# A change to a kernel

A Trainium2 kernel in Tile for eight cores. Each change is traced through the code before it is run; then its result is given, and at the end why.

## The inputs

From the reference program:

~~~python
kernel_name = 'mk_perceiver_d1_seqx_r4_c0166e'
~~~

The reference program's inputs, by name, type and shape, before any split over the cores:

~~~text
x: bfloat16 [8, 64, 256]
ctx_768: bfloat16 [8, 1601, 192]
L0_xattn_Wq: bfloat16 [256, 1024]
L0_xattn_Wk: bfloat16 [192, 1024]
L0_xattn_Wv: bfloat16 [192, 1024]
L0_xattn_Wo: bfloat16 [1024, 256]
L0_xattn_bo: bfloat16 [256]
L0_attn_norm_w: bfloat16 [256]
L0_attn_x_proj_w: bfloat16 [144, 256]
L0_attn_dt_proj_w: bfloat16 [256, 16]
L0_attn_dt_proj_b: bfloat16 [256]
L0_attn_A_log: bfloat16 [256, 64]
L0_attn_D: bfloat16 [256]
L0_attn_out_proj_w: bfloat16 [256, 256]
L0_ffn_weight: bfloat16 [256, 256]
L0_ffn_bias: bfloat16 [256]
~~~

## The kernel

This version passes the check below.

~~~python
import math
from concourse import mybir
BF = mybir.dt.bfloat16
F = mybir.dt.float32
I32 = mybir.dt.int32
ACT = mybir.ActivationFunctionType
OP = mybir.AluOpType
AX = mybir.AxisListType
KT = 13
LAST = 1601 - 12 * 128
nq = 32
PLAN = {"start": "ABA", "un": "CW", "pu": "B", "uta": "C", "pot": "ABA", "ot": "CB", "p1": "CABw", "sq": "C",
        "pv": "W", "f": "AA", "xrd": "BC", "pdt": "BCW", "az": "ABW", "dt": "l", "puu": "W", "u": "raCbc"}
PW = 416
C0 = 16
def input_shard_spec():
    b = ("core_a", "core_b", "hbm")
    return {"x": (b, None, None), "ctx_768": (b, None, None)}
def kernel(tc, ins, outs):
    nc = tc.nc
    V, S, G, T = nc.vector, nc.scalar, nc.gpsimd, nc.tensor
    out = outs[0]
    sb_cm = tc.sbuf_pool(name="sb", bufs=1)
    sb = sb_cm.__enter__()
    ps_cm = tc.psum_pool(name="ps", bufs=1)
    ps = ps_cm.__enter__()
    tiles = {}
    def tl(shape, dt, name):
        if name not in tiles:
            tiles[name] = sb.tile(shape, dt, name=name)
        return tiles[name]
    def pt(shape, dt, name, tag="gen", bufs=3):
        return ps.tile(shape, dt, name=name, tag=tag, bufs=bufs)
    S.preload_act_table_set("natural_log_exp_and_others")
    x_in = tl([65, 256], BF, "x_in")
    ctx = tl([128, 6, PW], BF, "ctx")
    ctxl = tl([LAST, 200], BF, "ctxl")
    wq = tl([128, 2, 1024], BF, "wq")
    wk = tl([96, 2, 1024], BF, "wk")
    wv = tl([96, 2, 1024], BF, "wv")
    wo = tl([128, 8, 256], BF, "wo")
    nw = tl([128, 2], BF, "nw")
    xpd = tl([16, 256], BF, "xpd")
    xbc = tl([128, 256], BF, "xbc")
    dtw = tl([128, 2, 16], BF, "dtw")
    dtb = tl([128, 256], BF, "dtb")
    alog = tl([128, 2, 64], BF, "alog")
    dD = tl([128, 2], BF, "dD")
    opw = tl([128, 2, 256], BF, "opw")
    fw = tl([128, 2, 256], BF, "fw")
    fb = tl([1, 256], BF, "fb")
    idf = tl([128, 128], F, "idf")
    V.memset(idf[:], 0.0)
    G.affine_select(out=idf[:], in_=idf[:], compare_op=OP.not_equal, fill=1.0, base=0,
                    pattern=[[-1, 128]], channel_multiplier=1)
    idb = tl([128, 128], BF, "idb")
    G.tensor_copy(idb[:], idf[:])
    zeros = tl([128, 512], BF, "zeros")
    V.memset(zeros[:], 0.0)
    eps = tl([128, 3], F, "eps")
    V.memset(eps[:, 2:3], -math.log(7.5))
    V.memset(eps[:, 0:1], 1e-5)
    V.memset(eps[:, 1:2], 1e-11)
    V.memset(ctx[:, :, C0 - 1:C0], 1.0)
    V.memset(ctx[:, :, C0 + 384:C0 + 385], 1.0)
    V.memset(ctxl[:, 0:1], 1.0)
    ones1 = tl([1, 64], BF, "ones1")
    V.memset(ones1[:], 1.0)
    onec = tl([128, 1], F, "onec")
    V.memset(onec[:], 1.0)
    V.memset(dtb[:], 0.0)
    ones = tl([128, nq], BF, "ones")
    V.memset(ones[:], 1.0)
    idx = tl([65, 64], BF, "idx")
    V.memset(idx[64:65], 1.0)
    G.tensor_copy(idx[0:64], idf[0:64, 0:64])
    meanb = tl([128, 128], BF, "meanb")
    V.memset(meanb[:], 1.0 / 256)
    def row(nm):
        return ins[nm][:].rearrange("(o d) -> o d", o=1)
    cx = ins["ctx_768"]
    main = cx[0, 0:1536, :].rearrange("(p t) c -> p (t c)", p=128)
    D = nc.sync.dma_start
    D(out=x_in[0:64], in_=ins["x"][0, :, :])
    D(out=wk[:], in_=ins["L0_xattn_Wk"][:, :].rearrange("(k p) f -> p k f", p=96))
    D(out=wq[:], in_=ins["L0_xattn_Wq"][:, :].rearrange("(k p) f -> p k f", p=128))
    for i in range(2):
        D(out=ctx[:, 3 * i:3 * i + 3, C0:C0 + 384],
          in_=main[:, 1152 * i:1152 * i + 1152].rearrange("p (t c) -> p t c", c=384))
    D(out=ctxl[:, 1:193], in_=cx[0, 1536:1601, :])
    D(out=xpd[:], in_=ins["L0_attn_x_proj_w"][0:16, :])
    D(out=xbc[:], in_=ins["L0_attn_x_proj_w"][16:144, :])
    D(out=dtw[:], in_=ins["L0_attn_dt_proj_w"][:, :].rearrange("(k p) r -> p k r", p=128))
    D(out=opw[:], in_=ins["L0_attn_out_proj_w"][:, :].rearrange("(k p) d -> p k d", p=128))
    with nc.allow_non_contiguous_dma(reason="small vectors"):
        D(out=nw[:], in_=ins["L0_attn_norm_w"][:].rearrange("(k p) -> p k", p=128))
        D(out=dD[:], in_=ins["L0_attn_D"][:].rearrange("(k p) -> p k", p=128))
    D(out=wv[:], in_=ins["L0_xattn_Wv"][:, :].rearrange("(k p) f -> p k f", p=96))
    D(out=wo[:], in_=ins["L0_xattn_Wo"][:, :].rearrange("(k p) d -> p k d", p=128))
    D(out=x_in[64:65], in_=row("L0_xattn_bo"))
    D(out=dtb[0:1], in_=row("L0_attn_dt_proj_b"))
    D(out=alog[:], in_=ins["L0_attn_A_log"][:, :].rearrange("(k p) n -> p k n", p=128))
    D(out=fw[:], in_=ins["L0_ffn_weight"][:, :].rearrange("(k p) d -> p k d", p=128))
    D(out=fb[:], in_=row("L0_ffn_bias"))
    def ctx_rows(kt, n, aug):
        if kt == 12:
            return ctxl[0:n, 0:193] if aug else ctxl[0:n, 1:193]
        o = C0 + 192 * (kt % 2)
        if not aug:
            return ctx[0:n, kt // 2, o:o + 192]
        return ctx[0:n, kt // 2, o - 1:o + 192] if kt % 2 == 0 else ctx[0:n, kt // 2, o:o + 193]
    def rows_of(kt):
        return 128 if kt < 12 else LAST
    order = tc.manual_schedule(engines={mybir.EngineType.PE})
    order.__enter__()
    st1 = tl([64, 6], F, "st1")
    V.bn_stats(st1[:], x_in[0:64])
    mv1 = tl([64, 2], F, "mv1")
    V.bn_aggr(mv1[:], st1[:])
    rs1 = tl([64, 1], F, "rs1")
    S.activation(rs1[:], mv1[:, 1:2], ACT.Ln, bias=eps[0:64, 0:1])
    S.activation(rs1[:], rs1[:], ACT.Exp, scale=-0.5)
    xn1 = tl([64, 256], BF, "xn1")
    V.tensor_scalar(xn1[:], x_in[0:64], mv1[:, 0:1], rs1[:], op0=OP.subtract, op1=OP.mult)
    warm = pt([128, 512], F, "warm")
    for _ in range(6):
        T.matmul(warm[:], lhsT=zeros[:, 0:128], rhs=zeros[:], start=True, stop=True)
    px = pt([128, 2, 64], BF, "px")
    for k in range(2):
        T.transpose(px[:, k, :], xn1[:, k * 128:(k + 1) * 128], idb[0:64, 0:64])
    xn1T = tl([128, 2, 64], BF, "xn1T")
    V.tensor_copy(xn1T[:], px[:])
    wkT = tl([128, 8, 192], BF, "wkT")
    for g in range(2):
        pw = pt([128, 4, 192], BF, "pw")
        for i in range(4):
            hp = 4 * g + i
            for k in range(2):
                T.transpose(pw[:, i, k * 96:(k + 1) * 96], wk[:, k, hp * 128:(hp + 1) * 128], idb[0:96, 0:96])
        (S.copy if g else V.tensor_copy)(wkT[:, 4 * g:4 * g + 4, :], pw[:])
    qT = tl([128, 8, 64], BF, "qT")
    for g in range(2):
        pq = pt([128, 4, 64], F, "pq")
        for i in range(4):
            hp = 4 * g + i
            for k in range(2):
                T.matmul(pq[:, i, :], lhsT=wq[:, k, hp * 128:(hp + 1) * 128], rhs=xn1T[:, k, :],
                         start=(i == 0 and k == 0), stop=(k == 1), skip_group_check=True)
        (V.tensor_copy if g else S.copy)(qT[:, 4 * g:4 * g + 4], pq[:])
    ctxT = tl([96, 2, KT * 128], BF, "ctxT")
    def ctx_transpose(k0, k1):
        pc = pt([96, 2, 4, 128], BF, "pc")
        for kt in range(k0, k1):
            n = rows_of(kt)
            for k in range(2):
                T.transpose(pc[:, k, kt - k0, 0:n], ctx_rows(kt, n, False)[:, k * 96:(k + 1) * 96], idb[0:n, 0:n])
        for k in range(2):
            for lo, hi, w in ((k0, min(k1, 12), 128), (max(k0, 12), k1, LAST)):
                if lo < hi:
                    src = pc[:, k, lo - k0:hi - k0, 0:w]
                    dst = ctxT[:, k, lo * 128:lo * 128 + (hi - lo) * w].rearrange("p (a b) -> p a b", b=w)
                    V.tensor_copy(dst, src)
    ctx_transpose(0, 4)
    qt = [tl([96, 2, 2, 8, nq], BF, "qt%d" % i) for i in range(2)]
    later = []
    for k in range(2):
        for h2 in range(2):
            pqt = pt([96, 8, 64], F, "pqt", tag="u", bufs=2) if k else pt([96, 8, 64], F, "pqt")
            r = slice(h2 * 64, h2 * 64 + 64)
            for hp in range(8):
                T.matmul(pqt[:, hp, :], lhsT=wkT[r, hp, k * 96:(k + 1) * 96], rhs=qT[r, hp, :],
                         start=(hp == 0), stop=True, skip_group_check=True)
            (V.tensor_copy if h2 else S.copy)(qt[0][:, k, h2], pqt[:, :, 0:nq])
            later.append((qt[1][:, k, h2], pqt[:, :, nq:2 * nq]))
    def prep_scan_weights():
        nwf = tl([128, 2], F, "nwf")
        G.tensor_copy(nwf[:], nw[:])
        xbcT = tl([128, 2, 192], BF, "xbcT")
        pp = pt([128, 2, 128], BF, "pp")
        for k in range(2):
            T.transpose(pp[:, k, :], xbc[:, k * 128:(k + 1) * 128], idb[:])
        for k in range(2):
            V.tensor_scalar(xbcT[:, k, 0:128], pp[:, k, :], nwf[:, k:k + 1], None, op0=OP.mult)
            G.tensor_copy(xbcT[:, k, 128:192], xbcT[:, k, 64:128])
        yield
        dtwT = tl([16, 256], BF, "dtwT")
        pd = pt([16, 2, 128], BF, "pd")
        for k in range(2):
            T.transpose(pd[:, k, :], dtw[:, k, :], idb[:])
        V.tensor_copy(dtwT[:], pd[:].rearrange("p k d -> p (k d)"))
        yield
        yield
        opwT = tl([128, 2, 256], BF, "opwT")
        po = pt([128, 2, 256], BF, "po")
        for k in range(2):
            for o in range(2):
                T.transpose(po[:, k, o * 128:(o + 1) * 128], opw[:, o, k * 128:(k + 1) * 128], idb[:])
        dDf = tl([128, 2], F, "dDf")
        G.tensor_copy(dDf[:], dD[:])
        for k in range(2):
            V.tensor_scalar(opwT[:, k, :], po[:, k, :], dDf[:, k:k + 1], None, op0=OP.mult)
        opwp = tl([128, 2, 2, 128], BF, "opwp")
        for o in range(2):
            for h in range(2):
                for f in range(2):
                    src = opw[:, o, f * 128:f * 128 + 128].rearrange("p (r h w j) -> p h w r j", r=4, h=2, w=2)[:, h]
                    G.tensor_copy(opwp[:, o, h, f * 64:f * 64 + 64].rearrange("p (w r j) -> p w r j", w=2, r=4), src)
        yield
        yield
        wdl = tl([128, 2, 256], BF, "wdl")
        pl = pt([128, 2, 256], F, "pl")
        for k in range(2):
            T.matmul(pl[:, k, :], lhsT=xpd[:, k * 128:(k + 1) * 128], rhs=dtwT[:], start=True, stop=True,
                     skip_group_check=True)
        for k in range(2):
            V.tensor_scalar(wdl[:, k, :], pl[:, k, :], nwf[:, k:k + 1], None, op0=OP.mult)
        yield
        yield
        opwS = tl([128, 2, 256], BF, "opwS")
        pn = pt([128, 2, 256], BF, "pn")
        for k in range(2):
            for o in range(2):
                T.transpose(pn[:, k, o * 128:(o + 1) * 128], opwp[:, o, k, :], idb[:])
        V.tensor_copy(opwS[:], pn[:])
        sel = tl([128, 2, 2, 4, 8], BF, "sel")
        for c in range(2):
            G.tensor_copy(sel[:, :, c], idf[:].rearrange("p (g x h t) -> p x h g t", x=2, h=2, t=8)[:, 0])
        expA = tl([128, 2, 64], BF, "expA")
        S.activation(expA[:], alog[:], ACT.Exp)
        m16 = tl([128, 16], BF, "m16")
        m8 = tl([128, 8], BF, "m8")
        mrh = tl([128, 8], BF, "mrh")
        mg = tl([128, 8], F, "mg")
        with nc.allow_low_precision(reason="zeros and ones"):
            V.tensor_reduce(m16[:], idf[:].rearrange("p (g j) -> p j g", g=8), axis=AX.X, op=OP.add)
            V.tensor_reduce(m8[:], idf[:].rearrange("p (g j) -> p j g", g=16), axis=AX.X, op=OP.add)
            V.tensor_reduce(mrh[:], idf[:].rearrange("p (g j) -> p g j", g=8), axis=AX.X, op=OP.add)
        V.tensor_reduce(mg[:], idf[:].rearrange("p (h g j) -> p g h j", h=2, g=8), axis=AX.XY, op=OP.add)
        mk1 = tl([128, 16, 34], BF, "mk1")
        mk2 = tl([128, 8, 32], BF, "mk2")
        G.tensor_copy(mk1[:], m16[:].unsqueeze(2).to_broadcast([128, 16, 34]))
        G.tensor_copy(mk2[:], m8[:].unsqueeze(2).to_broadcast([128, 8, 32]))
        expAm = tl([128, 2, 8, 64], BF, "expAm")
        for f in range(2):
            G.tensor_tensor(expAm[:, f], expA[:, f].unsqueeze(1).to_broadcast([128, 8, 64]),
                            mrh[:].unsqueeze(2).to_broadcast([128, 8, 64]), op=OP.mult)
        for i in range(2):
            G.memset(tl([128, 4, 128], BF, "lb%d" % i)[:], 0.0)
            G.memset(tl([128, 4, 153], BF, "cbd%d" % i)[:], 0.0)
            G.memset(tl([128, 128], BF, "u%d" % i)[:], 0.0)
            G.memset(tl([128, 2, 2, 64], BF, "uT%d" % i)[:], 0.0)
            G.memset(tl([128, 2, 2, 64], BF, "xrD%d" % i)[:], 0.0)
            G.memset(tl([128, 2, 34], BF, "dtr%d" % i)[:], 1e36)
    def quantize(src, p, nb, dst, tag):
        am = tl([p, nb], F, "am" + tag)
        V.tensor_reduce(am[:], src, axis=AX.X, op=OP.max, apply_absolute_value=True)
        sc = tl([p, nb], F, "sc" + tag)
        V.tensor_scalar(sc[:], am[:], 1.0 / 7.5, 1e-30, op0=OP.mult, op1=OP.max)
        rc = tl([p, nb], F, "rc" + tag)
        V.reciprocal(rc[:], sc[:])
        v = tl([p, nb, 32], F, "v" + tag)
        V.tensor_tensor(v[:], src, rc[:].unsqueeze(2).to_broadcast([p, nb, 32]), op=OP.mult)
        to_grid(v, p, nb, sc, dst, tag)
    def to_grid(v, p, nb, sc, dst, tag):
        m = tl([p, nb, 32], F, "m" + tag)
        V.tensor_scalar(m[:].bitcast(I32), v[:].bitcast(I32), 0x7F800000, None, op0=OP.bitwise_and)
        V.tensor_scalar(m[:], m[:], 1.0, 1.5 * 2.0 ** 20, op0=OP.max, op1=OP.mult)
        V.scalar_tensor_tensor(v[:], v[:], -(2.0 ** -20), m[:], op0=OP.add, op1=OP.add)
        V.tensor_tensor(v[:], v[:], m[:], op=OP.subtract)
        V.tensor_tensor(dst, v[:], sc[:].unsqueeze(2).to_broadcast([p, nb, 32]), op=OP.mult)
    def prep_centred():
        woc = tl([128, 8, 256], BF, "woc")
        wom = tl([128, 8], F, "wom")
        for g in range(4):
            w = slice(2 * g, 2 * g + 2)
            V.tensor_reduce(wom[:, w], wo[:, w, :], axis=AX.X, op=OP.add)
            V.tensor_scalar(wom[:, w], wom[:, w], 1.0 / 256, None, op0=OP.mult)
            G.tensor_tensor(woc[:, w, :], wo[:, w, :], wom[:, w].unsqueeze(2).to_broadcast([128, 2, 256]),
                            op=OP.subtract)
        xc = tl([65, 2, 256], BF, "xc")
        xcf = tl([65, 256], F, "xcf")
        xm = tl([65, 1], F, "xm")
        V.tensor_reduce(xm[:], x_in[:], axis=AX.X, op=OP.add)
        V.scalar_tensor_tensor(xcf[:], xm[:].to_broadcast([65, 256]), -1.0 / 256, x_in[:], op0=OP.mult, op1=OP.add)
        G.tensor_copy(xc[:, 0], xcf[:])
        G.tensor_tensor(xc[:, 1], xcf[:], xc[:, 0], op=OP.subtract)
    def prep_ffn_weights():
        wd = tl([128, 2, 256], BF, "wd")
        quantize(fw[:].rearrange("p k (b e) -> p (k b) e", e=32), 128, 16,
                 wd[:].rearrange("p k (b e) -> p (k b) e", e=32), "w")
        prep_centred()
        for _ in range(9):
            yield
        wdT = tl([128, 2, 256], BF, "wdT")
        po = pt([128, 2, 256], BF, "po")
        for k in range(2):
            for o in range(2):
                T.transpose(po[:, k, o * 128:(o + 1) * 128], wd[:, o, k * 128:(k + 1) * 128], idb[:])
        V.tensor_copy(wdT[:], po[:])
    den = tl([128, 8], F, "den")
    def run(work):
        for _ in work:
            pass
    def new_u():
        return [pt([128, 2, 256], F, "U", tag="u", bufs=2) for _ in range(2)]
    def ucol(kt):
        return slice(1, 194) if kt % 2 else slice(0, 193)
    def attend(i, work=None, first=0, drain=True):
        U = new_u()
        p, work = {}, work or iter(())
        drop = 0 if drain else 1
        def scores(kt):
            n = rows_of(kt)
            if i == 0 and kt == 0:
                for dst, src in later:
                    V.tensor_copy(dst, src)
            if i == 0 and kt in (2, 4, 7):
                ctx_transpose(*{2: (4, 6), 4: (6, 10), 7: (10, 13)}[kt])
            s = pt([128, 512], F, "s", tag="s", bufs=3)
            for k in range(2):
                T.matmul(s[0:n, :], lhsT=ctxT[:, k, kt * 128:kt * 128 + n],
                         rhs=qt[i][:, k].rearrange("p a b q -> p (a b q)"), start=(k == 0), stop=(k == 1))
            p[kt] = sb.tile([128, 512], BF, name="p", bufs=4)
            S.activation(p[kt][0:n, :], s[0:n, :], ACT.Exp, scale=0.125)
        for kt in range(-2, KT):
            if kt + 2 < KT:
                scores(kt + 2)
            if kt < 0:
                continue
            if first <= kt < KT - drop:
                next(work, None)
            n = rows_of(kt)
            for j in range(4):
                T.matmul(U[j // 2][:, j % 2, ucol(kt)], lhsT=p[kt][0:n, j * 128:(j + 1) * 128],
                         rhs=ctx_rows(kt, n, True), start=(kt == 0 and j % 2 == 0), stop=(kt == KT - 1),
                         skip_group_check=True)
            if first <= kt < KT - drop:
                next(work, None)
        if drain:
            run(work)
        return U
    def attend_max(i):
        U = new_u()
        for j in range(4):
            qcols = qt[i][:].rearrange("p k a b q -> p k (a b q)")
            mx = tl([128, 4], F, "rowmax")
            sp = []
            for b in range(4):
                w = min(512, 1601 - 512 * b)
                s = pt([128, 512], F, "smax", tag="gen" if b < 3 else "s", bufs=3)
                for k in range(2):
                    T.matmul(s[:, 0:w], lhsT=qcols[:, k, j * 128:(j + 1) * 128],
                             rhs=ctxT[:, k, 512 * b:512 * b + w], start=(k == 0), stop=(k == 1))
                V.tensor_reduce(mx[:, b:b + 1], s[:, 0:w], axis=AX.X, op=OP.max)
                sp.append(s)
            nm = tl([128, 1], F, "nm")
            V.tensor_reduce(nm[:], mx[:], axis=AX.X, op=OP.max)
            V.tensor_scalar(nm[:], nm[:], -0.125, None, op0=OP.mult)
            pr = tl([128, 1601], BF, "pr")
            for b in range(4):
                w = min(512, 1601 - 512 * b)
                S.activation(pr[:, 512 * b:512 * b + w], sp[b][:, 0:w], ACT.Exp, bias=nm[:], scale=0.125)
            for kt in range(KT):
                n = rows_of(kt)
                pp = pt([128, 128], BF, "pp", tag="s", bufs=3)
                T.transpose(pp[0:n, :], pr[:, kt * 128:kt * 128 + n], idb[:])
                p = tl([128, 128], BF, "pT%d" % (kt % 2))
                V.tensor_copy(p[0:n, :], pp[0:n, :])
                T.matmul(U[j // 2][:, j % 2, ucol(kt)], lhsT=p[0:n, :], rhs=ctx_rows(kt, n, True),
                         start=(kt == 0 and j % 2 == 0), stop=(kt == KT - 1), skip_group_check=True)
        return U
    x1T = tl([128, 2, 2, 2, 64], BF, "x1T")
    lnT = tl([128, 2, 2, 64], BF, "lnT")
    yx = tl([128, 2, 2, 64], BF, "yx")
    mean = tl([128, 128], F, "mean")
    V.memset(mean[:], 1.0 / 256)
    def finish_attention(i, U):
        rows = slice(i * nq, (i + 1) * nq)
        rden = tl([128, 4], F, "rden%d" % i)
        un = [tl([128, 2, 192], BF, "un%d%d" % (i, b)) for b in range(2)]
        for b in range(2):
            dd = den[:, i * 4 + 2 * b:i * 4 + 2 * b + 2]
            V.tensor_reduce(dd, U[b][:, :, 0:194:193], axis=AX.X, op=OP.add)
            V.reciprocal(rden[:, 2 * b:2 * b + 2], dd)
        for jj in range(2):
            V.tensor_scalar(un[0][:, jj, :], U[0][:, jj, 1:193], rden[:, jj:jj + 1], None, op0=OP.mult)
            S.activation(un[1][:, jj, :], U[1][:, jj, 1:193], ACT.Copy, scale=rden[:, 2 + jj:3 + jj])
        yield
        yield "un"
        uT = tl([96, 2, 16, nq], BF, "uTa%d" % i)
        pu = [pt([96, 4, 128], BF, "pu") for _ in range(2)]
        for k in range(2):
            for j in range(4):
                T.transpose(pu[k][:, j, :], un[j // 2][:, j % 2, k * 96:(k + 1) * 96], idb[:])
        yield "pu"
        for k in range(2):
            V.tensor_copy(uT[:, k].rearrange("p h q -> p (h q)"),
                                                   pu[k][:].rearrange("p a b -> p (a b)"))
        yield "uta"
        yield
        yield
        poT = pt([128, 8, nq], F, "poT")
        for k in range(2):
            for hp in range(8):
                for h2 in range(2):
                    h = 2 * hp + h2
                    T.matmul(poT[h2 * 64:h2 * 64 + 64, hp, :], lhsT=wv[:, k, h * 64:(h + 1) * 64],
                             rhs=uT[:, k, h2 * 8 + hp, :], start=(k == 0 and hp == 0), stop=(k == 1),
                             skip_group_check=True)
        oT = tl([128, 8, nq], BF, "oT%d" % i)
        (S.copy if i else V.tensor_copy)(oT[:], poT[:])
        yield "pot"
        yield
        yield
        woc, xc = tiles["woc"], tiles["xc"]
        pc = pt([128, 2, nq], F, "pc")
        for k in range(2):
            for j in range(2):
                T.matmul(pc[:, k, :], lhsT=xc[:, j, k * 128:k * 128 + 128], rhs=idx[:, rows],
                         start=(k + j == 0), stop=False, skip_group_check=True)
        yield "ot"
        for k in range(2):
            for hp in range(8):
                T.matmul(pc[:, k, :], lhsT=woc[:, hp, k * 128:k * 128 + 128], rhs=oT[:, hp, :],
                         start=False, stop=(hp == 7), skip_group_check=True)
        tiles["p1"] = pc, oT
    def rows_out(i, oT):
        rows = slice(i * nq, (i + 1) * nq)
        n = str(i)
        p1 = pt([128, 2, nq], F, "p1")
        for k in range(2):
            T.matmul(p1[:, k, :], lhsT=x_in[:, k * 128:k * 128 + 128], rhs=idx[:, rows],
                     start=(k == 0), stop=False, skip_group_check=True)
        for k in range(2):
            for hp in range(8):
                T.matmul(p1[:, k, :], lhsT=wo[:, hp, k * 128:k * 128 + 128], rhs=oT[:, hp, :],
                         start=False, stop=(hp == 7), skip_group_check=True)
        xs = tl([128, 2, nq], F, "xs" + n)
        S.copy(xs[:], p1[:])
        G.tensor_copy(x1T[:, 0, :, :, rows], xs[:].unsqueeze(2).to_broadcast([128, 2, 2, nq]))
        G.tensor_tensor(x1T[:, 1, :, :, rows], xs[:].unsqueeze(2).to_broadcast([128, 2, 2, nq]),
                        x1T[:, 0, :, :, rows], op=OP.subtract)
    def scan_front(i, p1):
        rows = slice(i * nq, (i + 1) * nq)
        n = str(i)
        pc, oT = p1
        sq = tl([128, 2, nq], BF, "sq" + n)
        S.activation(sq[:], pc[:], ACT.Square)
        c = tl([128, 2, nq], F, "cen" + n)
        S.copy(c[:], pc[:])
        yield "p1"
        yield
        if i == 0:
            rows_out(i, oT)
        yield "sq"
        pv = pt([128, nq], F, "pv")
        for k in range(2):
            T.matmul(pv[:], lhsT=meanb[:], rhs=sq[:, k], start=(k == 0), stop=(k == 1))
        yield "pv"
        f2 = tl([128, nq], F, "f2" + n)
        S.activation(f2[:], pv[:], ACT.Ln, bias=eps[:, 1:2], scale=1.0 + 1e-6)
        S.activation(f2[:], f2[:], ACT.Exp, scale=-0.5)
        f1 = tl([128, nq], F, "f1" + n)
        S.activation(f1[:], pv[:], ACT.Ln, bias=eps[:, 0:1])
        S.activation(f1[:], f1[:], ACT.Exp, scale=-0.5)
        yield
        yield "f"
        xrD = tiles["xrD" + n]
        xrT = xrD[:, :, 0, 0:nq]
        V.tensor_tensor(xrD[:, :, :, 0:nq], c[:].unsqueeze(2).to_broadcast([128, 2, 2, nq]),
                        f2[:].unsqueeze(1).unsqueeze(1).to_broadcast([128, 2, 2, nq]), op=OP.mult)
        xw = tl([128, 2, nq], BF, "xw" + n)
        G.tensor_tensor(xw[:], xrT, nw[:].unsqueeze(2).to_broadcast([128, 2, nq]), op=OP.mult)
        lt = tl([128, 2, nq], BF, "lt" + n)
        G.tensor_tensor(lt[:], c[:], f1[:].unsqueeze(1).to_broadcast([128, 2, nq]), op=OP.mult)
        G.tensor_copy(lnT[:, :, :, rows], lt[:].unsqueeze(2).to_broadcast([128, 2, 2, nq]))
        wdl, xbcT = tiles["wdl"], tiles["xbcT"]
        yield "xrd"
        yield
        yield
        pdt = pt([128, 2, nq], F, "pdt")
        for kk in range(2):
            T.matmul(pdt[:, kk, :], lhsT=dtb[:, kk * 128:(kk + 1) * 128], rhs=ones[:],
                     start=(kk == 0), stop=False, skip_group_check=True)
        for kk in range(2):
            for k in range(2):
                T.matmul(pdt[:, kk, :], lhsT=wdl[:, k, kk * 128:(kk + 1) * 128], rhs=xrT[:, k, :],
                         start=False, stop=(k == 1), skip_group_check=True)
        pbc = pt([128, 128], F, "pbc")
        for k in range(2):
            T.matmul(pbc[:, 0:64], lhsT=xrD[:, k].rearrange("p h t -> p (h t)"), rhs=xbcT[:, k, 0:64],
                     start=(k == 0), stop=(k == 1), skip_group_check=True)
        for k in range(2):
            T.matmul(pbc[:, 64:64 + nq], lhsT=xbcT[:, k, 64:192], rhs=xrT[:, k, :],
                     start=False, stop=(k == 1), skip_group_check=True)
        yield "pdt"
        az = tl([128, 2, nq], F, "az" + n)
        S.activation(az[:], pdt[:], ACT.Abs)
        S.activation(az[:], az[:], ACT.Exp, scale=-1.0)
        S.activation(az[:], az[:], ACT.Ln, bias=1.0)
        yield
        yield "az"
        dt = tl([128, 2, nq], BF, "dt" + n)
        V.scalar_tensor_tensor(dt[:], pdt[:], 0.0, az[:], op0=OP.max, op1=OP.add)
        uT = tiles["uT" + n]
        V.tensor_tensor(uT[:, :, :, 0:nq], dt[:].unsqueeze(2).to_broadcast([128, 2, 2, nq]),
                        xw[:].unsqueeze(2).to_broadcast([128, 2, 2, nq]), op=OP.mult)
        dtr = tiles["dtr" + n]
        o = 1 - i
        V.tensor_copy(dtr[:, :, 1:nq + 1 - o], dt[:, :, o:])
        yield "dt"
        lb, cbd, mg = tiles["lb" + n], tiles["cbd" + n], tiles["mg"]
        bs = tl([128, 64], BF, "bs" + n)
        S.copy(bs[:], pbc[:, 0:64])
        for h in range(2):
            r = slice(h * 64, h * 64 + nq)
            G.tensor_tensor(lb[r, :, h * 64:h * 64 + 64], bs[r].unsqueeze(1).to_broadcast([nq, 4, 64]),
                            mg[r, 0:4].unsqueeze(2).to_broadcast([nq, 4, 64]), op=OP.mult)
        for h in range(2):
            r = slice(h * 64, h * 64 + 64)
            S.copy(cbd[r].rearrange("p g (a b) -> p g a b", b=17)[:, :, 0:8, h * 8],
                   pbc[r, 64:64 + nq].rearrange("p (g t) -> p g t", g=4))
        yield "ut"
        yield
        yield
        pu = pt([128, 2, 128], BF, "puu")
        for h in range(2):
            T.transpose(pu[:, h, :], uT[:, h].rearrange("p h t -> p (h t)"), idb[:])
        yield "puu"
        u = tiles["u" + n]
        for h in range(2):
            r = slice(h * 64, h * 64 + nq)
            (S.copy if h else V.tensor_copy)(
                u[r].rearrange("p (g j) -> p g j", j=16),
                pu[r].rearrange("p f (r h j) -> p (f r) h j", h=2, j=16)[:, :, h, :])
        yield "u"
        yield
        if i:
            rows_out(i, oT)
    def scan(i):
        n = str(i)
        seg = nq + i
        mk1, mk2, expAm = tiles["mk1"], tiles["mk2"], tiles["expAm"]
        dtr, u, lb, cbd = tiles["dtr" + n], tiles["u" + n], tiles["lb" + n], tiles["cbd" + n]
        rows = slice(i * nq, (i + 1) * nq)
        H = tl([128, 128, seg], BF, "H" + n)
        got = []
        def outputs(lo, hi, t0=0, t1=8):
            if not got:
                got.append(pt([128, 128], F, "yR"))
            yR = got[0]
            for t in range(t0, t1):
                for g in range(4):
                    T.matmul(yR[g * 32:g * 32 + 32, lo:hi], lhsT=cbd[:, g, t * 16:t * 16 + 32],
                             rhs=H[:, lo:hi, g * 8 + t + i], start=(t == 0 and lo == 0), stop=(t == 7),
                             skip_group_check=True, tile_position=(0, g * 32))
        b1, b2, es, pbs = {}, {}, {}, {}
        def left(q):
            f, w = q // 2, q % 2
            E = V if q == 0 else G
            if True:
                bd1 = sb.tile([128, 8, 34], BF, name="bd1", bufs=3)
                E.tensor_tensor(bd1[:, :, 0:seg], mk1[:, w * 8:w * 8 + 8, 0:seg],
                                dtr[:, f, 0:seg].unsqueeze(1).to_broadcast([128, 8, seg]), op=OP.mult)
                b1[q] = bd1
        def right(q):
            f, w = q // 2, q % 2
            E = V if q == 0 else G
            if True:
                bd2 = sb.tile([128, 8, 4, 8], BF, name="bd2", bufs=3)
                uv = u[:, f * 64:f * 64 + 64].rearrange("p (r w j) -> p w r j", r=4, w=2)[:, w]
                E.tensor_tensor(bd2[:], mk2[:].rearrange("p t (r j) -> p t r j", r=4),
                                uv.unsqueeze(1).to_broadcast([128, 8, 4, 8]), op=OP.mult)
                b2[q] = bd2
        def decays(c):
            q, r = c // 4, c % 4
            f = q // 2
            if q not in b1:
                left(q)
            pa = pt([128, 8, seg], F, "pa", tag="gen" if tiles["inside"] else "s", bufs=3)
            T.matmul(pa[:], lhsT=expAm[:, f, 2 * r:2 * r + 2, :].rearrange("p h n -> p (h n)"),
                     rhs=b1[q][:, :, 0:seg], start=True, stop=True)
            if r == 2 and q < 3:
                left(q + 1)
                right(q + 1)
            es[c] = sb.tile([128, 8 * seg], BF, name="e", bufs=6)
            S.activation(es[c][:], pa[:].rearrange("p d t -> p (d t)"), ACT.Exp, scale=-1.0)
        def inputs(c):
            q, r = c // 4, c % 4
            d0 = c * 8
            if q not in b2:
                right(q)
            if tiles["inside"] or tiles["early"]:
                pb = pt([128, 8, seg], F, "pb")
            else:
                pb = pt([128, 8, seg], F, "pb", tag="u", bufs=2)
            if i:
                T.matmul(pb[:, :, 0], lhsT=idb[:], rhs=tiles["H0"][:, d0:d0 + 8, nq - 1],
                         start=True, stop=True, skip_group_check=True)
            for g in range(4):
                T.matmul(pb[:, :, i + g * 8:i + g * 8 + 8].rearrange("p d t -> p t d"), lhsT=lb[:, g, :],
                         rhs=b2[q][:, :, r, :], start=(g == 0 and not i), stop=True, skip_group_check=True)
            pbs[c] = pb
        def states(c):
            d0 = c * 8
            pb = pbs.pop(c)
            V.tensor_tensor_scan(H[:, d0:d0 + 8, :].rearrange("p d t -> p (d t)"), es[c][:],
                                 pb[:].rearrange("p d t -> p (d t)"), 0.0, op0=OP.mult, op1=OP.add)
        pos = {"A": 0, "B": 0, "C": 0}
        def do(what):
            c = pos[what]
            if c < 16:
                pos[what] += 1
                {"A": decays, "B": inputs, "C": states}[what](c)
            return c < 16
        tiles["ctl%d" % i] = do, pos, left, right
        if i and tiles["early"]:
            yield
        while pos["C"] < 16:
            if pos["A"] == pos["C"]:
                do("A")
            if tiles["inside"]:
                yield
            if pos["A"] <= pos["C"] + (not tiles["inside"]):
                do("A")
            c = pos["C"]
            if c < 16:
                if pos["B"] == c:
                    do("B")
                do("C")
                if i and c >= 12:
                    outputs(0, 96, 2 * c - 24, 2 * c - 22)
                yield
        if i == 0:
            tiles["done"] = True
            yield
            for t in range(0, 8, 2):
                outputs(0, 128, t, t + 2)
                yield
        else:
            outputs(96, 128)
            keep_warm(512)
        yS = tl([128, 128], BF, "yS")
        V.tensor_copy(yS[:], got[0][:])
        yield
        pyt = pt([128, 2, 2, nq], F, "pyt")
        T.matmul(pyt[:].rearrange("p h c t -> p (h c t)"), lhsT=yS[:],
                 rhs=tiles["sel"][:].rearrange("p h c g t -> p (h c g t)"), start=True, stop=True)
        if i:
            keep_warm(512)
            keep_warm(256)
        yield
        V.tensor_copy(yx[:, :, :, rows], pyt[:])
    mine = tl([64, 256], BF, "mine")
    px = []
    def finish_early():
        pp = pt([128, 384], F, "px2")
        px[:] = [pp[:, 0:256], pp[:, 256:384]]
        for k in range(2):
            for j in range(2):
                T.matmul(px[0][:, k * 128:k * 128 + 128], lhsT=x1T[:, j, k].rearrange("p c q -> p (c q)"), rhs=idb[:],
                         start=(k + j == 0), stop=False, skip_group_check=True)
        yield
        for k in range(2):
            for j in range(2):
                T.matmul(px[1][k * 64:k * 64 + 64, :], lhsT=x1T[:, j, k, 0, :], rhs=idb[:],
                         start=False, stop=False, skip_group_check=True)
        yield
        yield from terms(tiles["opwT"], lnT, False)
    def terms(w, lhs, stop):
        for k in range(2):
            T.matmul(px[0], lhsT=lhs[:, k].rearrange("p c q -> p (c q)"), rhs=w[:, k], start=False,
                     stop=(stop and k == 1), skip_group_check=True)
        yield
        for k in range(2):
            for c in range(2):
                T.matmul(px[1][c * 64:c * 64 + 64, :], lhsT=lhs[:, k, c, :], rhs=w[:, k, c * 128:(c + 1) * 128],
                         start=False, stop=(stop and k == 1), skip_group_check=True)
    def finish():
        run(terms(tiles["opwS"], yx, True))
        for _ in range(10):
            keep_warm(512)
        st = tl([128, 6], F, "st3")
        V.bn_stats(st[:], px[0])
        mv = tl([128, 2], F, "mv3")
        V.bn_aggr(mv[:], st[:])
        lv = tl([128, 1], F, "lv3")
        rs = tl([128, 2], F, "rs3")
        S.activation(lv[:], mv[:, 1:2], ACT.Ln, bias=eps[:, 0:1])
        S.activation(rs[:, 0:1], lv[:], ACT.Exp, scale=-0.5, bias=eps[:, 2:3])
        S.activation(rs[:, 1:2], lv[:], ACT.Exp, scale=-0.5)
        v = tl([128, 4, 32], F, "vx")
        V.tensor_scalar(v[:].rearrange("p b e -> p (b e)"), px[1], mv[:, 0:1], None, op0=OP.subtract)
        am = tl([128, 4], F, "amx")
        V.tensor_reduce(am[:], v[:], axis=AX.X, op=OP.max, apply_absolute_value=True)
        sc = tl([128, 4], F, "scx")
        V.tensor_scalar(sc[:], am[:], rs[:, 0:1], 1e-30, op0=OP.mult, op1=OP.max)
        rc = tl([128, 4], F, "rcx")
        V.reciprocal(rc[:], sc[:])
        V.scalar_tensor_tensor(v[:], v[:], rs[:, 1:2], rc[:].unsqueeze(2).to_broadcast([128, 4, 32]),
                               op0=OP.mult, op1=OP.mult)
        xd = tl([128, 4, 32], BF, "xd")
        to_grid(v, 128, 4, sc, xd[:], "x")
        pxd = pt([128, 2, 64], BF, "pxd")
        T.transpose(pxd[:].rearrange("p c q -> p (c q)"), xd[:].rearrange("p b e -> p (b e)"), idb[:])
        xdT = tl([128, 2, 64], BF, "xdT")
        V.tensor_copy(xdT[:], pxd[:])
        res = px[0][0:64, :]
        T.matmul(res, lhsT=ones1[:], rhs=fb[:], start=False, stop=False, skip_group_check=True)
        for k in range(2):
            T.matmul(res, lhsT=xdT[:, k, :], rhs=tiles["wdT"][:, k, :], start=False, stop=(k == 1),
                     skip_group_check=True)
        V.tensor_copy(mine[:], res)
    def after_attention(i, U):
        yield from finish_attention(i, U)
        yield from scan_front(i, tiles["p1"])
    def prep():
        yield from prep_scan_weights()
        yield from prep_ffn_weights()
    def paced(work):
        for step in work:
            if step is None:
                yield
    def both(*works):
        for w in works:
            yield from w
    U0 = attend(0, prep(), 2)
    tail = paced(after_attention(0, U0))
    next(tail)
    tiles["inside"], tiles["done"], tiles["early"] = True, False, False
    scan0 = both(tail, scan(0))
    U1 = attend(1, scan0, 1, False)
    tiles["inside"] = False
    order.__exit__(None, None, None)
    def guard():
        okd = tl([128, 8], F, "okd")
        V.tensor_scalar(okd[:], den[:], 1e-18, None, op0=OP.is_ge)
        V.scalar_tensor_tensor(okd[:], den[:], 1e18, okd[:], op0=OP.is_le, op1=OP.mult)
        okm = tl([128, 1], F, "okm")
        V.tensor_reduce(okm[:], okd[:], axis=AX.X, op=OP.min)
        yield
        pok = pt([1, 1], F, "pok")
        T.matmul(pok[:], lhsT=okm[:], rhs=onec[:], start=True, stop=True)
        yield
        oki = tl([1, 1], I32, "oki")
        V.tensor_copy(oki[:], pok[:])
    def keep_warm(n):
        if "idle" not in tiles:
            tiles["idle"] = pt([128, 512], F, "idle", tag="s", bufs=3)
        T.matmul(tiles["idle"][:, 0:n], lhsT=idb[:], rhs=zeros[:, 0:n], start=True, stop=True)
    def fill(plan):
        do0, do1 = tiles["ctl0"][0], tiles["ctl1"][0]
        for a in plan:
            if a in "wW":
                keep_warm(512 if a == "W" else 256)
            elif a == "l":
                tiles["ctl1"][2](0)
            elif a == "r":
                tiles["ctl1"][3](0)
            else:
                (do0 if a in "ABC" else do1)(a.upper())
    with tc.manual_schedule(engines={mybir.EngineType.PE, mybir.EngineType.DVE, mybir.EngineType.Activation,
                                     mybir.EngineType.Pool}):
        chain = after_attention(1, U1)
        tiles["early"] = True
        scan1 = scan(1)
        next(scan1)
        fill(PLAN["start"])
        for step in chain:
            if step == "un":
                tiles["early"] = False
            fill(PLAN.get(step, ""))
        while tiles["ctl0"][1]["C"] < 16:
            fill("ABCW")
        extra = both(scan0, finish_early(), guard())
        for k in range(1, 16):
            next(scan1)
            if next(extra, extra) is extra:
                keep_warm(256)
        run(extra)
        run(scan1)
    with tc.manual_schedule(engines={mybir.EngineType.PE}):
        finish()
    good = nc.values_load(tiles["oki"][0:1, 0:1], min_val=0, max_val=128)
    with tc.If(good < 128, preferred_fallthrough_block=False):
        for i in range(2):
            run(after_attention(i, attend_max(i)))
            run(scan(i))
        run(finish_early())
        finish()
    ps_cm.__exit__(None, None, None)
    every = tl([64, 8, 256], BF, "every")
    with tc.collective(replica_groups=[list(range(8))], shared_outs=[every[:]], sems=1) as cc:
        (recv,) = cc.sems
        cc.remote_dma_broadcast_einops(every[:], mine[:], remote_sem=recv, repeat="R p f -> S p R f")
        cc.wait_inc(recv, 16, acquire=[every[:]])
    nc.sync.dma_start(out=out[:, :, :].rearrange("b q d -> q b d"), in_=every[:])
    sb_cm.__exit__(None, None, None)
~~~

## The check

Each version is built for the chip and then run in the instruction-level simulator with its race detector on. The run must end, and the outputs must be finite and agree with the reference within bounds. A version can fail by a data race, a semaphore race, a deadlock, NaN or inf, wrong values, a read of memory that it has not written, or a refusal by the build. The simulator fills memory that was never written with NaN and refuses most reads of bytes that still belong to an earlier tile. Tile gives a tile its slot at its first write; tiles of one tag take their slots in the order in which the code first writes them, while other ready work may be reordered; a deadlock over slots is found when the kernel is built. The race detector takes semaphore waits and drains, with what follows from them, as order. Queue order serves between TensorE's matmuls and transposes, except in the row-tile case below; on another engine it does not order a compute instruction's write after an earlier compute instruction's read, whatever the distance. It also counts as data races, when nothing orders them, two engines on one PSUM bank and 32-partition quadrant, reads included; two matmuls from different row tiles of one tiling mode into one bank and quadrant; and two Pool instructions in which different Q7 cores both read or both write the same 16 partitions, the cores being counted from each operand's start partition. A wait on an engine's compute instruction covers its earlier compute instructions. Most reads of SBUF or PSUM bytes last written under another tensor's name are refused, padding included.

## Change 1, to the kernel above

~~~diff
--- before.py
+++ after.py
@@ -271,17 +271,18 @@
     def prep_centred():
         woc = tl([128, 8, 256], BF, "woc")
         wom = tl([128, 8], F, "wom")
-        for g in range(4):
-            w = slice(2 * g, 2 * g + 2)
-            V.tensor_reduce(wom[:, w], wo[:, w, :], axis=AX.X, op=OP.add)
-            V.tensor_scalar(wom[:, w], wom[:, w], 1.0 / 256, None, op0=OP.mult)
-            G.tensor_tensor(woc[:, w, :], wo[:, w, :], wom[:, w].unsqueeze(2).to_broadcast([128, 2, 256]),
-                            op=OP.subtract)
+        junk = tl([128, 256], BF, "junk")
+        for g in range(8):
+            S.activation(junk[:], wo[:, g, :], ACT.Copy, scale=1.0 / 256, accum_out=wom[:, g:g + 1])
         xc = tl([65, 2, 256], BF, "xc")
         xcf = tl([65, 256], F, "xcf")
         xm = tl([65, 1], F, "xm")
-        V.tensor_reduce(xm[:], x_in[:], axis=AX.X, op=OP.add)
-        V.scalar_tensor_tensor(xcf[:], xm[:].to_broadcast([65, 256]), -1.0 / 256, x_in[:], op0=OP.mult, op1=OP.add)
+        S.activation(junk[0:65], x_in[:], ACT.Copy, scale=1.0 / 256, accum_out=xm[:])
+        for g in range(4):
+            w = slice(2 * g, 2 * g + 2)
+            G.tensor_tensor(woc[:, w, :], wo[:, w, :], wom[:, w].unsqueeze(2).to_broadcast([128, 2, 256]),
+                            op=OP.subtract)
+        G.tensor_tensor(xcf[:], x_in[:], xm[:].to_broadcast([65, 256]), op=OP.subtract)
         G.tensor_copy(xc[:, 0], xcf[:])
         G.tensor_tensor(xc[:, 1], xcf[:], xc[:, 0], op=OP.subtract)
     def prep_ffn_weights():
@@ -634,28 +635,29 @@
         if i == 0:
             tiles["done"] = True
             yield
-            for t in range(0, 8, 2):
-                outputs(0, 128, t, t + 2)
+            for t in range(0, 8, 4):
+                outputs(0, 128, t, t + 4)
+                yield
                 yield
         else:
             outputs(96, 128)
             keep_warm(512)
         yS = tl([128, 128], BF, "yS")
-        V.tensor_copy(yS[:], got[0][:])
-        yield
-        pyt = pt([128, 2, 2, nq], F, "pyt")
+        (V.tensor_copy if i else S.copy)(yS[:], got[0][:])
+        yield
+        pyt = pt([128, 2, 2, nq], F, "pyt", tag="u", bufs=2)
         T.matmul(pyt[:].rearrange("p h c t -> p (h c t)"), lhsT=yS[:],
                  rhs=tiles["sel"][:].rearrange("p h c g t -> p (h c g t)"), start=True, stop=True)
         if i:
             keep_warm(512)
             keep_warm(256)
         yield
-        V.tensor_copy(yx[:, :, :, rows], pyt[:])
+        (V.tensor_copy if i else S.copy)(yx[:, :, :, rows], pyt[:])
     mine = tl([64, 256], BF, "mine")
     px = []
     def finish_early():
-        pp = pt([128, 384], F, "px2")
-        px[:] = [pp[:, 0:256], pp[:, 256:384]]
+        p0, p1 = pt([128, 256], F, "px0"), pt([128, 128], F, "px1")
+        px[:] = [p0[:], p1[:]]
         for k in range(2):
             for j in range(2):
                 T.matmul(px[0][:, k * 128:k * 128 + 128], lhsT=x1T[:, j, k].rearrange("p c q -> p (c q)"), rhs=idb[:],
@@ -664,7 +666,7 @@
         for k in range(2):
             for j in range(2):
                 T.matmul(px[1][k * 64:k * 64 + 64, :], lhsT=x1T[:, j, k, 0, :], rhs=idb[:],
-                         start=False, stop=False, skip_group_check=True)
+                         start=(k + j == 0), stop=False, skip_group_check=True)
         yield
         yield from terms(tiles["opwT"], lnT, False)
     def terms(w, lhs, stop):
@@ -734,16 +736,17 @@
     order.__exit__(None, None, None)
     def guard():
         okd = tl([128, 8], F, "okd")
-        V.tensor_scalar(okd[:], den[:], 1e-18, None, op0=OP.is_ge)
-        V.scalar_tensor_tensor(okd[:], den[:], 1e18, okd[:], op0=OP.is_le, op1=OP.mult)
-        okm = tl([128, 1], F, "okm")
-        V.tensor_reduce(okm[:], okd[:], axis=AX.X, op=OP.min)
-        yield
-        pok = pt([1, 1], F, "pok")
-        T.matmul(pok[:], lhsT=okm[:], rhs=onec[:], start=True, stop=True)
+        oke = tl([128, 8], F, "oke")
+        G.tensor_scalar(okd[:], den[:], 1e-18, None, op0=OP.is_ge)
+        G.tensor_scalar(oke[:], den[:], 1e18, None, op0=OP.is_le)
+        G.tensor_tensor(okd[:], okd[:], oke[:], op=OP.mult)
+        yield
+        pok = pt([1, 1], F, "pok", tag="u", bufs=2)
+        for j in range(8):
+            T.matmul(pok[:], lhsT=okd[:, j:j + 1], rhs=onec[:], start=(j == 0), stop=(j == 7))
         yield
         oki = tl([1, 1], I32, "oki")
-        V.tensor_copy(oki[:], pok[:])
+        S.copy(oki[:], pok[:])
     def keep_warm(n):
         if "idle" not in tiles:
             tiles["idle"] = pt([128, 512], F, "idle", tag="s", bufs=3)
@@ -781,8 +784,8 @@
         run(scan1)
     with tc.manual_schedule(engines={mybir.EngineType.PE}):
         finish()
-    good = nc.values_load(tiles["oki"][0:1, 0:1], min_val=0, max_val=128)
-    with tc.If(good < 128, preferred_fallthrough_block=False):
+    good = nc.values_load(tiles["oki"][0:1, 0:1], min_val=0, max_val=1024)
+    with tc.If(good < 1024, preferred_fallthrough_block=False):
         for i in range(2):
             run(after_attention(i, attend_max(i)))
             run(scan(i))
~~~

### Trace

1. Hunks in order.
 - `prep_centred`: row means move from DVE to ScalarE `accum_out`. New tile `junk` [128,256] BF. The subtraction for `xcf` moves to Pool.
 - `scan`, i == 0: four output steps of two t become two of four t, each followed by two yields. The `yS` and `yx` copies go to ScalarE for i == 0. `pyt` moves from tag "gen" to tag "u".
 - `finish_early`: the single PSUM tile `px2` [128,384] becomes `px0` [128,256] and `px1` [128,128], both in tag "gen" with 3 slots. The start flag for `px[1]` becomes `start=(k + j == 0)`.
 - `guard`: comparisons on Pool, new tile `oke`. `pok` moves to tag "u" with eight accumulating matmuls, and `oki` is copied by ScalarE.
 - Threshold 128 becomes 1024.

2. Means. `S.activation(junk[:], wo[:, g, :], ACT.Copy, scale=1.0 / 256, accum_out=wom[:, g:g + 1])` sums scaled elements. For g = 0, 3 and 7 the columns 0, 3 and 7 of `wom` get the mean. The Trainium skill's ScalarE tables page says the accumulator output adds the fp32 results along the free dim, so the BF width of `junk` does not round the sum. The Pool op then computes `wo - wom` for w = 0:2 up to 6:8. `xm` is already the mean, so `x_in - xm` equals the old `xm * -1/256 + x_in`. All operands are in SBUF and start at partition 0. `junk` adds 512 bytes per partition and `oke` 32. Dependencies through named tiles get their waits from Tile. This hunk closes.

3. Step counts. Does the regrouping shift the pacing? Before: 4 yields from t = 0, 2, 4, 6. After: 2 trips of 2 yields, again 4. `outputs(0, 128, 0, 4)` has t == 0, where `start=(t == 0 and lo == 0)` fires once in each of the four quadrants; `outputs(0, 128, 4, 8)` reaches t == 7, the stop. Same 32 matmuls.

4. When each step falls. `attend(1, scan0, 1, False)` takes 22 steps: 12 from the tail's yields, then 10 in `scan(0)`, two per state chunk, so it is suspended at the yield after a `do("C")`. The fills finish C = 16. In the last loop the extra steps are then:
 - k=1: the `done` yield; k=2: t 0–3; k=3: nothing; k=4: t 4–7; k=5: nothing.
 - k=6: `yS` copy; k=7: `pyt` matmul.
 - k=8: `yx` copy and the `px0` matmuls; k=9: the `px1` matmuls; k=10 and k=11: `terms`, then guard's Pool ops.
 - k=12: `pok`; k=13: `oki`.
 `scan(1)` handled c = 0 through `"raCbc"`, so at trip k it handles c = k, and its `yR` appears at k = 12.

5. Can tag "gen" deadlock with two long-lived tiles? First writes are `yR` of scan 0 (k=2), `px0` (k=8), `px1` (k=9), `yR` of scan 1 (k=12), then `pxd` in `finish`. Scan 0's `yR` is read for the last time at k=6, so at k=12 a slot is free; scan 1's `yR` is read by its `yS` copy before `pxd`. Three slots suffice.

6. Tag "u", 2 slots: pb of c=7, `pyt` (k=7), pb of c=8. The last needs `states(7)`, issued at k=7. The pb of c=9 needs `states(8)` or the `yx` copy, both issued by the end of k=8. `pok` at k=12 is released by the ScalarE copy at k=13; pb of c=13 can use the slot freed by `states(12)`. No cycle.

7. Guard arithmetic. `okd` is 0 or 1 at 128 × 8 places; eight matmuls with `start=(j == 0)` sum 1024, exact in fp32. `good < 1024` agrees. `oke` is written before its read. No PSUM operand is on Pool, since `den` is in SBUF.

8. Written-bits of `px0`. The first matmul, `start=(k + j == 0)`, writes `px[0][:, 0:128]` on 128 partitions, so its bank is cleared in all four quadrants. The k = 1 columns 128:256 find clear bits and overwrite. That closes for `px0`.

9. Written-bits of `px1`. The destination is `px[1][k * 64:k * 64 + 64, :]`.
 - k=0, j=0: partitions 0–63, start True.
 - k=0, j=1: same place, accumulates.
 - k=1, j=0: partitions 64–127, `k + j` is 1, start False.
 - k=1, j=1: start False.
 Who clears quadrants 2 and 3 of this bank? The PSUM page of the Trainium skill says that a first matmul clears the 2 KiB bank only over the quadrants its output touches. The k=0 matmul touches quadrants 0 and 1. Before the change the 128-partition start on `px[0]` cleared the shared bank, which is why all of `px[1]` could run without start; the separate bank has lost that. Later `terms` matmuls all pass `start=False`, so nothing else clears it.

10. What do those bits hold? The bank is one of three "gen" slots, whose recent users are `pdt`, `pbc`, `puu`, `p1` and scan 0's `yR`. `p1` and `pdt` set columns 0–63 in all quadrants, `pbc` columns 0–95, `yR` columns 0–127. Only `puu`, made of BF transposes, leaves bits clear. With slots in rotation: `pdt` 1, `pbc` 2, `puu` 0, `p1` 1, `yR` 2, `px0` 0, `px1` 1. That puts `px1` on the slot of `p1`, with bits set in columns 0–63. Tile's choice of slot is not printed, but all except the slot of `puu` leave stale sums.

11. Effect. On partitions 64–127, `x1T` rows are added to the old tile's finite numbers. `finish` subtracts the mean from `px[1]`, quantizes, and transposes; `xdT[:, 1, :]` then feeds the FFN matmul into `res`. Half of the FFN's input channels are corrupted, on every core whose slot is stale. The add goes into PSUM inside TensorE, finite data on finite data, so NaN is not expected. Whether the simulator instead counts the accumulation as a read of another tile's bytes is not shown by the code.

12. Weighing. Slots, spaces, guard and means close. The missing start for k=1 is the single fault found, and nothing in the printed lines closes it unless `px1` happens to land on the bank last used by `puu`. The forecast is finite wrong values at the comparison, with a refusal for reading another tile's bytes as the second likelihood.

Verdict before the run: it gives wrong values (chance of passing: 8 in 100).

### Result

The version read memory that it had not written, or went out of bounds.

~~~text
concourse.bass_interp.WorkerFailure: Worker process crashed during simulation: 1 (exit code 1), 2 (exit code 1), 3 (exit code 1), 4 (exit code 1), 5 (exit code 1), 6 (exit code 1), 7 (exit code 1), 8 (exit code 1)
Worker 1 raised RuntimeError: Attempt to read data for psum tensor px1_1348 (id: 124) accessed memory that's potentially conflicting with
- p1_1153 (line 33, id: 97)
(The other workers' errors are in this exception's `raised`, and on stderr.)
~~~

## Trying a fix

Step 9 found this fault, and step 10 its slot: `px1_1348` sits on bytes of `p1_1153`, and the k=1 matmul into partitions 64 to 127 accumulates without a start. It needs its own start on quadrants 2 and 3; the k=0 start stays.

~~~diff
--- before.py
+++ after.py
@@ -667,5 +667,5 @@
             for j in range(2):
                 T.matmul(px[1][k * 64:k * 64 + 64, :], lhsT=x1T[:, j, k, 0, :], rhs=idb[:],
-                         start=(k + j == 0), stop=False, skip_group_check=True)
+                         start=(j == 0), stop=False, skip_group_check=True)
         yield
         yield from terms(tiles["opwT"], lnT, False)
~~~

With `start=(j == 0)` each half of `px1` clears its own two quadrants and overwrites all 128 columns, so the j=1 and `terms` matmuls add only to fresh sums. The k=1 start leaves quadrants 0 and 1 alone, as the two halves of `poT` already do. No tile, slot or wait is added. What remains is a fault hidden behind the stop, in the ScalarE row sums or the new guard; neither shows one in the code. Chance of passing: 88 in 100.

The patched version passed the check.

The check confirms the patched version on all eight cores in the simulator; it was not run on a chip. The patch cures the fault: one start flag changes, no wait, tile or copy is added, and nothing of the change is given up. Only the complete version was tested, so the row sums on ScalarE, the new `pyt` tag and the guard are not proven one by one. The printed lines show no second place to mend.

## Why change 1 failed

The Trainium skill's PSUM page decides the case: a first matmul clears written-bits over its 2 KiB bank only in the 32-partition quadrants that it writes. Before the change the 128-partition start on `px[0]` cleared the bank that `px[1]` shared in `px2`. By the same page a chip would add the stale sums with no error, giving wrong values in columns 0–63 of the k=1 half (not run).

The trace in hindsight. Steps 9 and 10 reached the cause and even the right earlier tile: "That puts `px1` on the slot of `p1`". Step 12 and the verdict then put wrong values at the comparison first and the refusal second. Step 11 had left the point open: "Whether the simulator instead counts the accumulation as a read of another tile's bytes is not shown by the code." The check's own text bears on it: most reads of bytes last written under another tensor's name are refused, and a matmul that adds onto a set bit has to read its destination. Such a refusal comes before any output exists to compare. The silent stale sum is the chip's behaviour, and the trace gave it as the checker's.

Step 11's "Half of the FFN's input channels are corrupted" is also too wide. With bits set in columns 0–63 alone, the stale sums reach 64 of the 256 channels, a quarter, since the start of `p1` had cleared the other columns' bits in all four quadrants.

To carry over. When a PSUM tile is split into two banks, check that in each new bank every 32-partition quadrant that is accumulated into is covered by a starting matmul issued before the other matmuls there, or, on trn2, that the region is set to zero first and no matmul there starts; in this simulator an accumulation onto an earlier tile's set bits is a refused read, met before any comparison of values.
